# A change to a kernel

A Trainium2 kernel in raw Bass. Each change is traced through the code before it is run; then its result is given, and at the end why.

## The inputs

From the reference program:

~~~python
kernel_name = 'mk_decoder_preln_d1_seqx_r8_3325a3'
~~~

The reference program's inputs, by name, type and shape:

~~~text
x: float32 [4, 256, 256]
ctx_512: float32 [4, 256, 64]
mask_SxS2_bk1: bool [256, 256]
mask_BxS2_bf0: bool [4, 256]
L0_attn_q_w: float32 [256, 256]
L0_attn_q_b: float32 [256]
L0_attn_k_w: float32 [256, 256]
L0_attn_k_b: float32 [256]
L0_attn_v_w: float32 [256, 256]
L0_attn_v_b: float32 [256]
L0_attn_o_w: float32 [256, 256]
L0_attn_o_b: float32 [256]
L0_xattn_Wq: float32 [64, 64]
L0_xattn_bq: float32 [64]
L0_xattn_Wk: float32 [64, 64]
L0_xattn_bk: float32 [64]
L0_ffn_SU_ug: float32 [256]
L0_ffn_SU_dp: float32 [1024]
L0_ffn_Wscale_ug: float32 [2048]
L0_ffn_Wscale_dp: float32 [256]
L0_ffn_W_up: float32 [1024, 256]
L0_ffn_W_gate: float32 [1024, 256]
L0_ffn_W_down: float32 [256, 1024]
~~~

## The kernel

This version passes the check below. Parts that the changes do not touch are left out, as marked.

~~~python
import concourse.bass as bass
import numpy as np
from concourse import mybir
from contextlib import ExitStack
F32 = mybir.dt.float32
F32R = mybir.dt.float32r
BF16 = mybir.dt.bfloat16
U8 = mybir.dt.uint8
I32 = mybir.dt.int32
ALU = mybir.AluOpType
ACT = mybir.ActivationFunctionType
P = 128
BATCH, SEQ, HID = 4, 256, 256
CTX = 64
CTX1 = CTX + 1
HD = 16
HPB = P // HD
INTER = 1024
TOK = BATCH * SEQ
TILES = TOK // P
ST = SEQ // P
FB = HID // P
JB = INTER // P
WDP = 2
WDB = JB // WDP
STAGES = (JB - 1).bit_length()
CHUNK = 512
LN_EPS = 1e-5
Z_EPS = 1e-6
BANKS = 8
WARM, WARM_MORE = 8, 2
MASKED = 3.0e35
HIGHEST = 1.0e20
SW = P + HPB
X_AT = P + 2 * CTX1
RING = 4
ALONE = 2
PAIR = slice(ALONE, BATCH)
ROW_HI, ROW_LO, ROW_ONE, BIAS_ROWS = 0, 32, 64, 65
V_SUG, V_SUD, V_WSUG, V_COLS = 0, 2, 10, 26
K_COLS, Q_COLS = slice(0, HID), slice(HID, 2 * HID)
U_COLS = (slice(SEQ, 2 * SEQ), slice(2 * SEQ, 4 * SEQ))
UG_ORDER = (0, 2, 1, 3)
PASSES = ((0, 1, 0), (0, 0, 0), (1, 1, 0), (1, 0, 0), (0, 0, 1), (1, 0, 1))
X_PASSES = ((0, 0, 0), (1, 0, 0), (0, 1, 0), (1, 1, 0), (0, 0, 1), (1, 0, 1))
HEAD = (("mx", 0), ("u", 0), ("T1", 0), ("u", 1), ("K", 0), ("V", 0), ("Q", 0), ("T1", 1), ("SC", 0),
        ("ST", 0), ("K", 1), ("NUM", 0), ("V", 1), ("T1", 2), ("AT", 0), ("Q", 1), ("OUT", 0), ("ST", 1),
        ("K", 2), ("NUM", 1), ("V", 2), ("SC", 2), ("T1", 3), ("SC", 3), ("AT", 1), ("Q", 2), ("OUT", 1),
        ("ST", 2), ("SC", 1), ("T3", 0), ("K", 3), ("XH", 0), ("V", 3), ("Q", 3), ("NUM", 2), ("ST", 3),)
SIDE = {(0, 3): (("WD", 0), ("WD", 1), ("T3", 1), ("AT", 2),), (0, 4): (("WD", 2),),
        (0, 5): (("WD", 3), ("XH", 1), ("OUT", 2),), (0, 6): (("NUM", 3),), (0, JB): (("AT", 3),),
        (0, JB + 1): (("OUT", 3),), (1, 1): (("T3", 2),), (1, 6): (("T3", 3),), (1, 7): (("XH", 2),),
        (1, JB + 1): (("XH", 3),)}
def hadamard(n):
    h = np.ones((1, 1), np.float32)
    while h.shape[0] < n:
        h = np.block([[h, h], [h, -h]])
    return h.astype(np.float32)
def banks_of(group, i):
    return [(group, i, t) for t in range(2)] if group in ("NUM", "Y", "GG") else [(group, i, 0)]
def schedule():
    order = [g for name, i in HEAD for g in banks_of(name, i)]
    for b in range(ALONE):
        for j in range(JB):
            order += [("GU", JB * b + j, 0)]
            order += [g for name, i in SIDE.get((b, j), ()) for g in banks_of(name, i)]
        order += banks_of("Y", b)
        order += [g for j in (JB, JB + 1, JB + 2) for name, i in SIDE.get((b, j), ()) for g in banks_of(name, i)]
    for j in range(JB):
        order += banks_of("GG", j)
        order += [g for name, i in SIDE.get((ALONE, j), ()) for g in banks_of(name, i)]
    for b in range(ALONE, BATCH):
        order += banks_of("Y", b)
    return [g for g in order if g not in (("SC", 0, 0), ("SC", 1, 0))]
def decoder_kernel(nc, x_first, x, ctx_t, w_qkv, bias, w_o, w_ug, w_d, vec, row, row_wsd, mask, const, out):
    bank_of, turn_of = {}, {}
    for n, group in enumerate(schedule()):
        bank_of[group], turn_of[group] = n % (BANKS - 1), n // (BANKS - 1)
    for b in range(ST):
        bank_of["SC", b, 0], turn_of["SC", b, 0] = BANKS - 1, b
    stack = ExitStack()
    with stack:
        def sb(name, shape, dt=F32):
            return stack.enter_context(nc.sbuf_tensor(name, shape, dt))
        def sem(name):
            return stack.enter_context(nc.semaphore(name))
# ... lines 87 to 90 left out
        wqkv = watt[:, 0:6 * FB * HID].rearrange("p (l c f o) -> p l c f o", l=2, c=3, f=FB)
        wo = watt[:, 6 * FB * HID:].rearrange("p (l f o) -> p l f o", l=2, f=FB)
        mx = sb("mx", [CTX1, CTX1])
# ... lines 94 to 96 left out
        bias_r = sb("bias_r", [BIAS_ROWS, 2 * HID], F32R)
        ones = sb("ones", [BIAS_ROWS, HID], F32R)
# ... lines 99 to 110 left out
        neg1 = sb("neg1", [P, 1])
# ... lines 112 to 114 left out
        xT = sb("xT", [P, 2, 2, FB, SEQ], F32R)
        eq = sb("eq", [P, FB * SEQ])
        ek = sb("ek", [P, ST * HID])
# ... lines 118 to 120 left out
        kp = sb("kp", [P, 2, ST, HID])
        vx = sb("vx", [P, 2, ST * FB, SW])
# ... lines 123 to 154 left out
        qkv_raw = wd_b[:, 0:FB * 3, :].rearrange("p (c f) o -> p c f o", c=3)
        bias_raw = kvs[0:BIAS_ROWS, :, :].rearrange("p b e -> p (b e)")[:, 0:2 * HID]
        bytes_of = score[:, :, :].rearrange("p b s -> p (b s)").bitcast(U8)
        msum = bytes_of[:, 0:TILES * SEQ].rearrange("p (b i s) -> p b i s", b=BATCH, i=ST)
        mkey = bytes_of[:, TILES * SEQ:(TILES + BATCH) * SEQ].rearrange("p (b s) -> p b s", b=BATCH)
        mss = bytes_of[:, (TILES + BATCH) * SEQ:(TILES + BATCH + ST) * SEQ].rearrange("p (i s) -> p i s", i=ST)
        masks = bytes_of[:, TILES * SEQ:(TILES + BATCH + ST) * SEQ]
        bank = [stack.enter_context(nc.psum_tensor(f"bank{i}", [P, 512], F32)) for i in range(BANKS)]
        full = [sem(f"bank_full{i}") for i in range(BANKS)]
        read = [sem(f"bank_read{i}") for i in range(BANKS)]
        probs = bank[BANKS - 1]
        def B(name, i, t=0):
            return bank[bank_of[name, i, t]]
        def wait_full(eng, name, i, t=0):
            eng.wait_ge(full[bank_of[name, i, t]], turn_of[name, i, t] + 1)
        def read_of(name, i, t=0):
            return read[bank_of[name, i, t]]
        def wait_read(eng, name, i, t=0):
            eng.wait_ge(read[bank_of[name, i, t]], turn_of[name, i, t] + 1)
        loads = "x0 x1 x2 cst wk wv wq ctx bias vec row wsd mask wo wd ug0 ug1 ug2 ug3".split()
        ld = {n: sem("ld_" + n) for n in loads}
        st_out = [sem(f"st_out{t}") for t in range(TILES)]
        names = ("fills junk bias_zero ones "
                 "stats1 aggr1 nmean1 eps1 rstd1 xn1 nmr1 stats2 aggr2 eps2 rstd2 stats3 aggr3 nmean3 eps3 rstd3 nmr3 xn3 "
                 "w_hi w_lo0 w_lo1 w_lo2 bias_hi bias ctx_hi ctx_lo u_first u_hi wo_hi wo_lo msum mbias xb had_ready sc_up "
                 "ug_hi ug_lo fly pre_hi pre_lo wd wd_hi "
                 "xT_hi ek eq z_eps z_inv at_hi "
                 "sx logit prob rsum x2 "
                 "sug_neg mix_in mix_out mix_lo1 mix_lo2 mix_lo3 x3_hi xh_hi sg h_hi h_lo y_low h_hi2 h_lo2").split()
        s = {n: sem("s_" + n) for n in names}
        block = stack.enter_context(nc.Block())
        @block.sync
        def _(sp):
            sp.dma_start(first[:, 0:X_AT + ST * HID], x_first).then_inc(ld["x0"], 16)
            sp.dma_start(ctxT, ctx_t).then_inc(ld["ctx"], 16)
            sp.dma_start(qkv_raw[:, 0], w_qkv[0]).then_inc(ld["wk"], 16)
            sp.dma_start(qkv_raw[:, 1], w_qkv[1]).then_inc(ld["wv"], 16)
            sp.dma_start(xs[:, ST:2 * ST, :], x[0]).then_inc(ld["x1"], 16)
            sp.dma_start(qkv_raw[:, 2], w_qkv[2]).then_inc(ld["wq"], 16)
            sp.dma_start(masks, mask).then_inc(ld["mask"], 16)
            sp.dma_start(cst[:, :], const).then_inc(ld["cst"], 16)
            sp.dma_start(xs[:, 2 * ST:, :].rearrange("p (b i) d -> p b (i d)", b=BATCH - 2), x[1:].rearrange("b p i d -> p b (i d)")).then_inc(ld["x2"], 16)
            sp.dma_start(wd_a[:, :, :], w_d).then_inc(ld["wd"], 16)
            sp.dma_start(rows[:, 0:2, :], row).then_inc(ld["row"], 16)
            sp.dma_start(wo_raw, w_o).then_inc(ld["wo"], 16)
            sp.dma_start(vecs[:, :], vec).then_inc(ld["vec"], 16)
            for n, c in enumerate(UG_ORDER):
                if n == 2:
                    sp.wait_ge(s["ctx_lo"], 2)
                    wait_full(sp, "SC", 0)
                sp.dma_start(stage[n], w_ug[c]).then_inc(ld[f"ug{n}"], 16)
            sp.dma_start(rows[:, 2, :], row_wsd).then_inc(ld["wsd"], 16)
            for t in range(TILES):
                wait_read(sp, "Y", t // ST, t % ST)
                sp.dma_start(out[:, t, :], xs[:, t, :]).then_inc(st_out[t], 16)
            for t in range(TILES):
                sp.wait_ge(st_out[t], 16)
        @block.gpsimd
        def _(pool):
            g = nc.gpsimd
            def rstd_of(n, b):
                two = slice(2 * b, 2 * b + 2)
                pool.wait_ge(s[f"aggr{n}"], 2 * b + 2)
                g.tensor_scalar(veps[:, n - 1, two], mv[:, n - 1, two, 1], LN_EPS, 1.0, ALU.add, ALU.mult).then_inc(s[f"eps{n}"], 1)
                pool.wait_ge(s[f"eps{n}"], b + 1)
                g.tensor_tensor(rstd[:, n - 1, two], veps[:, n - 1, two], mhalf[:, 0:2], ALU.pow).then_inc(s[f"rstd{n}"], 1)
            def shift_of(n, b):
                two = slice(2 * b, 2 * b + 2)
                pool.wait_ge(s[f"rstd{n}"], b + 1)
                pool.wait_ge(s[f"nmean{n}"], b if n == 1 else b + 1)
                g.tensor_tensor(nmr[:, n - 1, two], nmean[:, n - 1, two], rstd[:, n - 1, two], ALU.mult).then_inc(s[f"nmr{n}"], 1)
            def ctx_lo(c):
                cols = U_COLS[c]
                pool.wait_ge(s["ctx_hi"], c + 1)
                g.tensor_tensor(ctxr[:, 1, cols], ctxT[:, cols], ctxr[:, 0, cols].bitcast(F32), ALU.subtract)\
                    .then_inc(s["ctx_lo"], 1)
            def w_lo(c):
                pool.wait_ge(s["w_hi"], c + 1)
                g.tensor_tensor(wqkv[:, 1, c], qkv_raw[:, c], wqkv[:, 0, c].bitcast(F32), ALU.subtract).then_inc(s[f"w_lo{c}"], 1)
            def wo_lo():
                pool.wait_ge(s["wo_hi"], 1)
                g.tensor_tensor(wo[:, 1, :, :], wo_raw, wo[:, 0, :, :].bitcast(F32), ALU.subtract).then_inc(s["wo_lo"], 1)
            def scale_up():
                pool.wait_ge(ld["vec"], 16)
                g.tensor_tensor(sc_up[:, :], vecs[:, V_WSUG:V_WSUG + JB], vecs[:, V_SUD:V_SUD + JB], ALU.mult).then_inc(s["sc_up"], 1)
            def mask_sum():
                pool.wait_ge(ld["mask"], 16)
                both, keys = msum.bitcast(I32), mkey.bitcast(I32)
                for i in range(ST):
                    g.tensor_tensor(both[:, :, i, :], mss[:, i:i + 1, :].bitcast(I32).to_broadcast([P, BATCH, SEQ // 4]),
                                    keys, ALU.add).then_inc(s["msum"], 1)
            def add_ob(b):
                if b == 0:
                    pool.wait_ge(ld["row"], 16)
                pool.wait_ge(s["xn1"], 2 * b + 2)
                two = slice(2 * b, 2 * b + 2)
                g.tensor_tensor(xs[:, two, :], xs[:, two, :], rows[:, 0:1, :].to_broadcast([P, ST, HID]), ALU.add)\
                    .then_inc(s["xb"], 1)
# ... lines 253 to 263 left out
            def ug_lo(n):
                c = UG_ORDER[n]
                pool.wait_ge(s["ug_hi"], n + 1)
                g.tensor_tensor(wug[:, 1, :, c * CHUNK:(c + 1) * CHUNK], stage[n],
                                wug[:, 0, :, c * CHUNK:(c + 1) * CHUNK].bitcast(F32), ALU.subtract).then_inc(s["ug_lo"], 1)
            def x3_lo(b):
                pool.wait_ge(s["x3_hi"], b + 1)
                g.tensor_tensor(x3T[:, b % 2, 1, :, :], mix[:, :, :], x3T[:, b % 2, 0, :, :].bitcast(F32), ALU.subtract)\
                    .then_inc(s[f"mix_lo{b}"], 1)
            def h_lo(n):
                pool.wait_ge(s["h_hi"], n + 1)
                g.tensor_tensor(hs[:, 1, n % JB, :], sg[:, n % RING, :], hs[:, 0, n % JB, :].bitcast(F32), ALU.subtract)\
                    .then_inc(s["h_lo"], 1)
            def h_lo_pair(j):
                for i, b in enumerate(range(ALONE, BATCH)):
                    pool.wait_ge(s["h_hi2"], 2 * j + i + 1)
                    g.tensor_tensor(hs_of[b][:, 1, j, :], sg2[:, j % RING, i, :], hs_of[b][:, 0, j, :].bitcast(F32),
                                    ALU.subtract).then_inc(s["h_lo2"], 1)
# ... lines 282 to 347 left out
        def _(act):
# ... lines 349 to 353 left out
            def table(function, n):
                a.activation(table_in[:, n:n + 1], neg1[:, :], function)
            def one_rows():
                a.mul(ones[:, :], neg1[0:BIAS_ROWS, :].to_broadcast([BIAS_ROWS, HID]), -1.0).then_inc(s["ones"], 1)
            def negate_mean(n, b):
                two = slice(2 * b, 2 * b + 2)
                act.wait_ge(s[f"aggr{n}"], 2 * b + 2)
                a.mul(nmean[:, n - 1, two], mv[:, n - 1, two, 0], -1.0).then_inc(s[f"nmean{n}"], 1)
            def ctx_hi(c):
                cols = U_COLS[c]
                act.wait_ge(ld["ctx"], 16)
                a.copy(ctxr[:, 0, cols], ctxT[:, cols]).then_inc(s["ctx_hi"], 1)
            def mask_bias():
                act.wait_ge(s["msum"], 2)
                a.mul(mbias[:, :, :].rearrange("p t s -> p (t s)"), bytes_of[:, 0:TILES * SEQ], MASKED).then_inc(s["mbias"], 1)
            def mx_copy():
                wait_full(act, "mx", 0)
                a.mul(mx[:, :], B("mx", 0)[0:CTX1, 0:CTX1], -float(CTX) ** -0.5).then_inc(read_of("mx", 0), 1)
            def u_copy():
                wait_full(act, "u", 0)
                a.copy(u_first, B("u", 0)[0:CTX1, 0:SEQ]).then_inc(s["u_first"], 1)
            def u_hi(c):
                wait_full(act, "u", c)
                cols = U_COLS[c]
                a.copy(ux[:, 0, cols], B("u", c)[0:CTX1, cols.start - c * 512:cols.stop - c * 512]).then_inc(s["u_hi"], 1)
            def wo_hi():
                act.wait_ge(ld["wo"], 16)
                a.copy(wo[:, 0, :, :], wo_raw).then_inc(s["wo_hi"], 1)
            def w_hi(name, c):
                act.wait_ge(ld[name], 16)
                a.copy(wqkv[:, 0, c], qkv_raw[:, c]).then_inc(s["w_hi"], 1)
            def bias_hi(cols):
                act.wait_ge(ld["bias"], 16)
                a.copy(bias_r[:, cols], bias_raw[:, cols]).then_inc(s["bias_hi"], 1)
            def normalise(n, b, into):
                act.wait_ge(s[f"nmr{n}"], b if n == 1 else b + 1)
                if b >= 2:
                    wait_full(act, "T1" if n == 1 else "T3", b - 2)
                if n == 3 and b == 0:
                    act.wait_ge(s["ug_lo"], 1)
                for i in range(ST):
                    t = ST * b + i
                    a.activation(into[:, b % 2, i, :], xs[:, t, :], ACT.Identity, bias=nmr[:, n - 1, t:t + 1],
                                 scale=rstd[:, n - 1, t:t + 1]).then_inc(s[f"xn{n}"], 1)
            def xT_hi(b):
                wait_full(act, "T1", b)
                if b >= 2:
                    wait_full(act, "Q", b - 2)
                a.copy(xT[:, b % 2, 0, :, :].rearrange("p f s -> p (f s)"), B("T1", b)[:, :]).then_inc(s["xT_hi"], 1)
            def score_evac(b):
                wait_full(act, "SC", b)
                a.copy(score[:, b - ST, :], B("SC", b)[:, :]).then_inc(read_of("SC", b), 1)
            def exp_k(b):
                wait_full(act, "K", b)
                if b:
                    wait_read(act, "K", b - 1)
                a.activation(ek[:, :], B("K", b)[:, :], ACT.Exp, bias=neg1[:, :]).then_inc(s["ek"], 1)
            def exp_q(b):
                wait_full(act, "Q", b)
                if b:
                    wait_read(act, "Q", b - 1)
                else:
                    wait_full(act, "SC", 0)
                a.activation(eq[:, :], B("Q", b)[:, :], ACT.Exp, bias=neg1[:, :]).then_inc(s["eq"], 1)
            def at_hi(b):
                wait_full(act, "AT", b)
                if b:
                    wait_full(act, "OUT", b - 1)
                a.copy(aT[:, 0, :, :].rearrange("p g s -> p (g s)"), B("AT", b)[:, :]).then_inc(s["at_hi"], 1)
            def hadamards():
                act.wait_ge(ld["cst"], 16)
                act.wait_ge(ld["vec"], 16)
                for k in range(FB):
                    a.activation(had_x[:, k, :], had, ACT.Copy, scale=vecs[:, V_SUG + k:V_SUG + k + 1]).then_inc(s["had_ready"], 1)
                act.wait_ge(s["had_ready"], 2)
                a.mul(had_x[:, 2, :], had_x[:, 1, :].bitcast(F32), -1.0)
                a.copy(had_d[:, :], had).then_inc(s["had_ready"], 1)
            def ug_hi(n):
                c = UG_ORDER[n]
                act.wait_ge(ld[f"ug{n}"], 16)
                a.copy(wug[:, 0, :, c * CHUNK:(c + 1) * CHUNK], stage[n]).then_inc(s["ug_hi"], 1)
            def prob(b):
                act.wait_ge(s["logit"], 2 * b + 2)
                for t in range(ST * b, ST * b + ST):
                    i = t % ST
                    a.activation(probs[:, i * SEQ:(i + 1) * SEQ], probs[:, i * SEQ:(i + 1) * SEQ], ACT.Exp, bias=low[:, t:t + 1], scale=-1.0,
                                 accum_out=row_sum[:, t:t + 1]).then_inc(s["prob"], 1)
            def negate_sug():
                act.wait_ge(ld["vec"], 16)
                a.mul(sug_neg[:, :], vecs[:, V_SUG + 1:V_SUG + 2], -1.0).then_inc(s["sug_neg"], 1)
            def mix_in(b):
                wait_full(act, "T3", b)
                if b >= 2:
                    act.wait_ge(s[f"mix_lo{b - 1}"], 1)
                else:
                    wait_read(act, "K", BATCH - 1)
                a.activation(mix[:, 0, :], B("T3", b)[:, 0:SEQ], ACT.Copy, scale=vecs[:, V_SUG:V_SUG + 1]).then_inc(s["mix_in"], 1)
            def x3_hi(b):
                if b == 0:
                    wait_full(act, "T3", b)
                else:
                    wait_read(act, "T3", b)
                if b >= 2:
                    wait_full(act, "XH", b - 2)
                src = mix[:, :, :].rearrange("p f s -> p (f s)") if b else B("T3", b)[:, :]
                a.copy(x3T[:, b % 2, 0, :, :].rearrange("p f s -> p (f s)"), src).then_inc(s["x3_hi"], 1)
            def xh_hi(b):
                wait_full(act, "XH", b)
                if b >= 2:
                    wait_full(act, "WD", WDB - 1)
                a.mul(xh[b][:, 0, :, :].rearrange("p f s -> p (f s)"), B("XH", b)[:, :], float(HID) ** -0.5)\
                    .then_inc(s["xh_hi"], 1)
            def pre_hi(n):
                part = slice(n * JB // 2, (n + 1) * JB // 2)
                act.wait_ge(s["fly"], 2 * STAGES)
                if n:
                    wait_full(act, "Q", BATCH - 1)
                a.copy(pre[n][:, 0, :, :], wd_b[:, part, :]).then_inc(s["pre_hi"], 1)
            def wd_hi(n):
                act.wait_ge(s["wd"], n + 1)
                a.mul(wdh[:, 0, WDP * n:WDP * (n + 1), :].rearrange("p j o -> p (j o)"), B("WD", n)[:, :],
                      float(INTER) ** -0.5).then_inc(s["wd_hi"], 1)
# ... lines 476 to 484 left out
            def h_hi(n):
                wait_read(act, "GU", n)
                if n == 0:
                    wait_full(act, "SC", 1)
                if n % JB == 0 and n:
                    wait_full(act, "Y", n // JB - 1, 1)
                a.copy(hs[:, 0, n % JB, :], sg[:, n % RING, :]).then_inc(s["h_hi"], 1)
            def silu_pair(j):
                wait_full(act, "GG", j, 0)
                if j >= RING:
                    act.wait_ge(s["h_lo2"], 2 * (j - RING) + 2)
                a.activation(sg2[:, j % RING, :, :].rearrange("p b s -> p (b s)"), B("GG", j, 0)[:, :], ACT.Silu,
                             scale=vecs[:, V_WSUG + JB + j:V_WSUG + JB + j + 1]).then_inc(read_of("GG", j, 0), 1)
            def h_hi_pair(j):
                wait_read(act, "GG", j, 1)
                if j == 0:
                    wait_full(act, "Y", ALONE - 1, 1)
                for i, b in enumerate(range(ALONE, BATCH)):
                    a.copy(hs_of[b][:, 0, j, :], sg2[:, j % RING, i, :]).then_inc(s["h_hi2"], 1)
            mx_copy()
            one_rows()
            w_hi('wk', 0)
            bias_hi(K_COLS)
            xT_hi(0)
            w_hi('wv', 1)
            bias_hi(Q_COLS)
            u_hi(0)
            w_hi('wq', 2)
            u_hi(1)
            exp_k(0)
            u_copy()
            negate_mean(1, 1)
# ... lines 517 to 627 left out
        def _(dve):
            v = nc.vector
            def ln_stats(n, b):
                two = slice(2 * b, 2 * b + 2)
                for t in range(2 * b, 2 * b + 2):
                    if n == 3:
                        dve.wait_ge(s["x2"], t + 1)
                    if n == 1:
                        dve.wait_ge(ld[f"x{min(b, 2)}"], 16)
                    v.bn_stats(st[:, n - 1, t, :], xs[:, t, :]).then_inc(s[f"stats{n}"], 1)
                for t in range(2 * b, 2 * b + 2):
                    dve.wait_ge(s[f"stats{n}"], t + 1)
                    v.bn_aggr(mv[:, n - 1, t, :], st[:, n - 1, t, :]).then_inc(s[f"aggr{n}"], 1)
            def normalise1(b):
                dve.wait_ge(s["rstd1"], b + 1)
                for t in range(ST * b, ST * b + ST):
                    v.tensor_scalar(xn[:, b % 2, t % ST, :], xs[:, t, :], mv[:, 0, t, 0:1], rstd[:, 0, t:t + 1],
                                    ALU.subtract, ALU.mult).then_inc(s["xn1"], 1)
            def bias_lo(n, cols):
                low_row = slice(ROW_LO, ROW_LO + 1)
                dve.wait_ge(s["bias_hi"], n + 1)
                v.tensor_tensor(bias_r[low_row, cols], bias_raw[low_row, cols], bias_r[low_row, cols].bitcast(F32), ALU.subtract)\
                    .then_inc(s["bias"], 1)
            def u_lo(c):
                dve.wait_ge(s["u_hi"], c + 1)
                cols = U_COLS[c]
                if c == 0:
                    dve.wait_ge(s["u_first"], 1)
                v.tensor_tensor(ux[:, 1, cols], B("u", c)[0:CTX1, cols.start - c * 512:cols.stop - c * 512],
                                ux[:, 0, cols].bitcast(F32), ALU.subtract).then_inc(read_of("u", c), 1)
            def wo_lo():
                dve.wait_ge(s["wo_hi"], 1)
                v.tensor_tensor(wo[:, 1, :, :], wo_raw, wo[:, 0, :, :].bitcast(F32), ALU.subtract).then_inc(s["wo_lo"], 1)
            def at_lo(b):
                dve.wait_ge(s["at_hi"], b + 1)
                v.tensor_tensor(aT[:, 1, :, :].rearrange("p g s -> p (g s)"), B("AT", b)[:, :],
                                aT[:, 0, :, :].rearrange("p g s -> p (g s)").bitcast(F32), ALU.subtract)\
                    .then_inc(read_of("AT", b), 1)
            def w_lo(c):
                dve.wait_ge(s["w_hi"], c + 1)
                v.tensor_tensor(wqkv[:, 1, c], qkv_raw[:, c], wqkv[:, 0, c].bitcast(F32), ALU.subtract).then_inc(s[f"w_lo{c}"], 1)
            def xT_lo(b):
                dve.wait_ge(s["xT_hi"], b + 1)
                v.tensor_tensor(xT[:, b % 2, 1, :, :].rearrange("p f s -> p (f s)"), B("T1", b)[:, :],
                                xT[:, b % 2, 0, :, :].rearrange("p f s -> p (f s)").bitcast(F32), ALU.subtract)\
                    .then_inc(read_of("T1", b), 1)
            def elu_k(b):
                dve.wait_ge(s["ek"], b + 1)
                if b >= 2:
                    wait_full(dve, "ST", b - 2)
                v.scalar_tensor_tensor(kp[:, b % 2, :, :].rearrange("p i d -> p (i d)"), ek[:, :], 1.0, B("K", b)[:, :],
                                       ALU.min, ALU.max).then_inc(read_of("K", b), 1)
            def v_add(b):
                wait_full(dve, "V", b)
                if b == 0:
                    dve.wait_ge(s["fills"], 2)
                    dve.wait_ge(ld["row"], 16)
                if b >= 2:
                    wait_full(dve, "ST", b - 2)
                v.tensor_tensor(vx[:, b % 2, :, 0:P].rearrange("p (i g) e -> p i g e", i=ST),
                                B("V", b)[:, :].rearrange("p (i g e) -> p i g e", i=ST, g=FB),
                                rows[:, 1:2, :].rearrange("p i (g e) -> p i g e", g=FB).to_broadcast([P, ST, FB, P]),
                                ALU.add).then_inc(read_of("V", b), 1)
            def elu_q(b):
                dve.wait_ge(s["eq"], b + 1)
                if b >= 2:
                    wait_full(dve, "NUM", b - 2, ST - 1)
                v.scalar_tensor_tensor(qT[:, b % 2, :, :], eq[:, :].rearrange("p (m s) -> p m s", m=FB), 1.0,
                                       B("Q", b)[:, :].rearrange("p (m s) -> p m s", m=FB),
                                       ALU.min, ALU.max).then_inc(read_of("Q", b), 1)
            def diagonal(b):
                wait_full(dve, "ST", b)
                v.tensor_tensor(kvs[:, b, :], B("ST", b)[:, 0:FB * SW], diag_mask, ALU.mult).then_inc(read_of("ST", b), 1)
            def num_of(b, i):
                return B("NUM", b, i)[:, 0:FB * SW].rearrange("p (g e) -> p g e", g=FB)
            def attend(b):
                for i in range(ST):
                    wait_full(dve, "NUM", b, i)
                    v.tensor_scalar(ze[:, b % 2, i, :].rearrange("p (g h) -> p g h", g=FB), num_of(b, i)[:, :, P:SW], Z_EPS, None,
                                    ALU.add).then_inc(s["z_eps"], 1)
                dve.wait_ge(s["z_eps"], 2 * b + 2)
                v.reciprocal(zi[:, b % 2, :, :], ze[:, b % 2, :, :]).then_inc(s["z_inv"], 1)
                dve.wait_ge(s["z_inv"], b + 1)
                if b >= 2:
                    wait_full(dve, "AT", b - 2)
                for i in range(ST):
                    v.tensor_tensor(at[:, b % 2, i, :].rearrange("p (g h d) -> p g h d", g=FB, d=HD),
                                    num_of(b, i)[:, :, 0:P].rearrange("p g (h d) -> p g h d", d=HD),
                                    zi[:, b % 2, i, :].rearrange("p (g h) -> p g h", g=FB).unsqueeze(3)
                                    .to_broadcast([P, FB, HPB, HD]), ALU.mult).then_inc(read_of("NUM", b, i), 1)
            def add_attn(b):
                wait_full(dve, "OUT", b)
                dve.wait_ge(s["xb"], b + 1)
                two = slice(2 * b, 2 * b + 2)
                v.tensor_tensor(xs[:, two, :], B("OUT", b)[:, :].rearrange("p (t d) -> p t d", t=ST), xs[:, two, :],
                                ALU.add).then_inc(read_of("OUT", b), 1)
                wait_read(dve, "OUT", b)
# ... lines 725 to 746 left out
            def softmax(b):
                two = slice(2 * b, 2 * b + 2)
                dve.wait_ge(s["prob"], 2 * b + 2)
                v.reciprocal(rsum[:, two], row_sum[:, two]).then_inc(s["rsum"], 1)
                dve.wait_ge(s["rsum"], b + 1)
                for t in range(2 * b, 2 * b + 2):
                    v.scalar_tensor_tensor(xs[:, t, :], probs[:, t % ST * SEQ:(t % ST + 1) * SEQ], rsum[:, t:t + 1], xs[:, t, :],
                                           ALU.mult, ALU.add).then_inc(s["x2"], 1)
# ... lines 755 to 758 left out
                v.scalar_tensor_tensor(mix[:, 1, :], B("T3", b)[:, SEQ:2 * SEQ], sug_neg[:, 0:1], mix[:, 0, :], ALU.mult, ALU.add)\
                    .then_inc(s["mix_out"], 1)
                v.scalar_tensor_tensor(mix[:, 0, :], B("T3", b)[:, SEQ:2 * SEQ], vecs[:, V_SUG + 1:V_SUG + 2], mix[:, 0, :],
                                       ALU.mult, ALU.add).then_inc(read_of("T3", b), 1)
# ... lines 763 to 768 left out
                v.tensor_tensor(x3T[:, b % 2, 1, :, :].rearrange("p f s -> p (f s)"), B("T3", b)[:, :],
                                x3T[:, b % 2, 0, :, :].rearrange("p f s -> p (f s)").bitcast(F32), ALU.subtract)\
                    .then_inc(read_of("T3", b), 1)
            def xh_lo(b):
                dve.wait_ge(s["xh_hi"], b + 1)
                v.scalar_tensor_tensor(xh[b][:, 1, :, :].rearrange("p f s -> p (f s)"), B("XH", b)[:, :], float(HID) ** -0.5,
                                       xh[b][:, 0, :, :].rearrange("p f s -> p (f s)").bitcast(F32), ALU.mult, ALU.subtract)\
                    .then_inc(read_of("XH", b), 1)
            def ctx_lo(c):
                cols = U_COLS[c]
                dve.wait_ge(s["ctx_hi"], c + 1)
                v.tensor_tensor(ctxr[:, 1, cols], ctxT[:, cols], ctxr[:, 0, cols].bitcast(F32), ALU.subtract)\
                    .then_inc(s["ctx_lo"], 1)
            def add_ob(b):
                if b == 0:
                    dve.wait_ge(ld["row"], 16)
                dve.wait_ge(s["xn1"], 2 * b + 2)
                two = slice(2 * b, 2 * b + 2)
                v.tensor_tensor(xs[:, two, :], xs[:, two, :], rows[:, 0:1, :].to_broadcast([P, ST, HID]), ALU.add)\
                    .then_inc(s["xb"], 1)
            def scale_up():
                dve.wait_ge(ld["vec"], 16)
                v.tensor_tensor(sc_up[:, :], vecs[:, V_WSUG:V_WSUG + JB], vecs[:, V_SUD:V_SUD + JB], ALU.mult).then_inc(s["sc_up"], 1)
            def pre_lo(n):
                part = slice(n * JB // 2, (n + 1) * JB // 2)
                dve.wait_ge(s["pre_hi"], n + 1)
                v.tensor_tensor(pre[n][:, 1, :, :], wd_b[:, part, :], pre[n][:, 0, :, :].bitcast(F32), ALU.subtract)\
                    .then_inc(s["pre_lo"], 1)
            def wd_scale(n):
                wait_full(dve, "WD", n)
                if n == 0:
                    dve.wait_ge(ld["wsd"], 16)
                w = B("WD", n)[:, :].rearrange("p (j o) -> p j o", o=HID)
                v.tensor_tensor(w, w, rows[:, 2:3, :].to_broadcast([P, WDP, HID]), ALU.mult).then_inc(s["wd"], 1)
            def wd_lo(n):
                dve.wait_ge(s["wd_hi"], n + 1)
                two = slice(WDP * n, WDP * (n + 1))
                v.scalar_tensor_tensor(wdh[:, 1, two, :].rearrange("p j o -> p (j o)"), B("WD", n)[:, :], float(INTER) ** -0.5,
                                       wdh[:, 0, two, :].rearrange("p j o -> p (j o)").bitcast(F32), ALU.mult, ALU.subtract)\
                    .then_inc(read_of("WD", n), 1)
            def hidden(n):
                dve.wait_ge(s["sg"], n + 1)
                if n == 0:
                    dve.wait_ge(s["sc_up"], 1)
                j = n % JB
                v.scalar_tensor_tensor(sg[:, n % RING, :], B("GU", n)[:, SEQ:2 * SEQ], sc_up[:, j:j + 1], sg[:, n % RING, :],
                                       ALU.mult, ALU.mult).then_inc(read_of("GU", n), 1)
            def hidden_pair(j):
                wait_full(dve, "GG", j, 1)
                wait_read(dve, "GG", j, 0)
                both = sg2[:, j % RING, :, :].rearrange("p b s -> p (b s)")
                v.scalar_tensor_tensor(both, B("GG", j, 1)[:, :], sc_up[:, j:j + 1], both, ALU.mult, ALU.mult)\
                    .then_inc(read_of("GG", j, 1), 1)
            def add_y(b):
                for i in range(ST):
                    t = ST * b + i
                    wait_full(dve, "Y", b, i)
                    if t < TILES - 1:
                        v.tensor_tensor(xs[:, t, :], B("Y", b, i)[:, HID:2 * HID], xs[:, t, :], ALU.add).then_inc(s["y_low"], 1)
                        dve.wait_ge(s["y_low"], t + 1)
                    v.tensor_tensor(xs[:, t, :], B("Y", b, i)[:, 0:HID], xs[:, t, :], ALU.add).then_inc(read_of("Y", b, i), 1)
            v.memset(bias_raw, 0.0).then_inc(s['bias_zero'], 1)
            ln_stats(1, 0)
            normalise1(0)
            w_lo(0)
            bias_lo(0, K_COLS)
            xT_lo(0)
            w_lo(1)
            ln_stats(1, 1)
            bias_lo(1, Q_COLS)
            w_lo(2)
            ln_stats(1, 2)
            u_lo(0)
            u_lo(1)
# ... lines 843 to 860 left out
            diagonal(1)
            times_score(0)
            logits(0)
            attend(1)
            elu_k(2)
            softmax(0)
            ln_stats(3, 0)
            at_lo(1)
            v_add(2)
            xT_lo(3)
            add_attn(1)
            ln_stats(2, 1)
            times_score(1)
            x3_lo(0)
            logits(1)
# ... lines 876 to 944 left out
            add_y(2)
            add_y(3)
        @block.tensor
        def _(pe):
            mm = nc.tensor.matmul
            def take(name, i, t=0):
                if turn_of[name, i, t]:
                    pe.wait_ge(read_of(name, i, t), turn_of[name, i, t])
                return B(name, i, t)
            def done(ins, name, i, t=0):
                ins.then_inc(full[bank_of[name, i, t]], 1)
            def warm(n):
                for _ in range(n):
                    mm(bank[BANKS - 1][:, :], junk[:, 0:P], junk, start=True, stop=True)
            def weights_product(_):
                dst = take("mx", 0)
                pe.wait_ge(ld["x0"], 16)
                done(mm(dst[0:CTX1, 0:CTX1], wx[:, CTX1:2 * CTX1], wx[:, 0:CTX1], start=True, stop=True), "mx", 0)
                warm(WARM_MORE)
            def project(c):
                if c == 0:
                    wait_read(pe, "mx", 0)
                    pe.wait_ge(ld["ctx"], 16)
                dst = take("u", c)
                done(mm(dst[0:CTX1, :], mx[:, :], ctxT[:, c * 512:(c + 1) * 512], start=True, stop=True), "u", c)
            def scores(b):
                if b == 0:
                    pe.wait_ge(s["u_first"], 1)
# ... lines 973 to 986 left out
            def turn(name, b, src):
                dst = take(name, b)
                for i in range(ST):
                    if name != "AT":
                        pe.wait_ge(s["xn" + name[1]], ST * b + i + 1)
                    for f in range(FB):
                        ins = nc.tensor.transpose(dst[:, f * SEQ + i * P:f * SEQ + (i + 1) * P], src[:, b % 2, i, f * P:(f + 1) * P],
                                                  ident)
                done(ins, name, b)
            def turn1(b):
                turn("T1", b, xn)
            def turn3(b):
                turn("T3", b, xn3)
            def kv_proj(name, b, c):
                dst = take(name, b)
                pe.wait_ge(s["xT_hi"], b + 1)
                if b == 0:
                    pe.wait_ge(s["w_hi"], c + 1)
                for i in range(ST):
                    into = dst[:, i * HID:(i + 1) * HID]
                    for n, (k, wa, xb) in enumerate(X_PASSES):
                        if b == 0 and i == 0 and wa:
                            pe.wait_ge(s[f"w_lo{c}"], 1)
                        if i == 0 and xb:
                            wait_read(pe, "T1", b)
                        ins = mm(into, xT[:, b % 2, xb, k, i * P:(i + 1) * P], wqkv[:, wa, c, k, :], start=(n == 0),
                                 stop=(name == "V" and n == len(X_PASSES) - 1))
                    if name == "K":
                        if b == 0 and i == 0:
                            pe.wait_ge(s["bias"], 1)
                            pe.wait_ge(s["ones"], 1)
                        ins = mm(into, ones[:, 0:P], bias_r[:, K_COLS], start=False, stop=True)
                done(ins, name, b)
            def k_proj(b):
                kv_proj("K", b, 0)
            def v_proj(b):
                kv_proj("V", b, 1)
            def q_proj(b):
                dst = take("Q", b)
                if b == 0:
                    pe.wait_ge(s["w_lo2"], 1)
                    pe.wait_ge(s["bias"], 2)
                wait_read(pe, "T1", b)
                for m in range(FB):
                    into = dst[:, m * SEQ:(m + 1) * SEQ]
                    for n, (k, wa, xb) in enumerate(PASSES):
                        mm(into, wqkv[:, wa, 2, k, m * P:(m + 1) * P], xT[:, b % 2, xb, k, :], start=(n == 0), stop=False)
                    ins = mm(into, bias_r[:, HID + m * P:HID + (m + 1) * P], ones[:, :], start=False, stop=True)
                done(ins, "Q", b)
            def state(b):
                wait_read(pe, "K", b)
                wait_read(pe, "V", b)
                dst = take("ST", b)
                for g in range(FB):
                    for i in range(ST):
                        ins = mm(dst[:, g * SW:(g + 1) * SW], kp[:, b % 2, i, g * P:(g + 1) * P], vx[:, b % 2, i * FB + g, :],
                                 start=(i == 0), stop=(i == ST - 1))
                done(ins, "ST", b)
# ... lines 1045 to 1053 left out
            def turn_at(b):
                for i in range(ST):
                    wait_read(pe, "NUM", b, i)
                turn("AT", b, at)
            def o_proj(b):
# ... lines 1059 to 1069 left out
            def w_down(n):
                pe.wait_ge(s["pre_lo"], n // 2 + 1)
                dst = take("WD", n)
                for part in range(2):
                    ins = mm(dst[:, :], had_d[:, :], pre[n // 2][:, part, WDP * (n % 2):WDP * (n % 2 + 1), :].rearrange("p n o -> p (n o)"),
                             start=(part == 0), stop=(part == 1))
                done(ins, "WD", n)
# ... lines 1077 to 1120 left out
            def high_products(dst, b, i, j):
                mm(dst[:, :].rearrange("p (l o) -> p l o", l=2), hs_of[b][:, 0, j, i * P:(i + 1) * P], wdh[:, :, j, :],
                   start=(j == 0), stop=(j == JB - 1))
            def low_product(dst, b, i, j):
                return mm(dst[:, 0:HID], hs_of[b][:, 1, j, i * P:(i + 1) * P], wdh[:, 0, j, :], start=False, stop=(j == JB - 1),
                          skip_group_check=True)
            def block_products(dst, b, i, j):
                for n, (wa, hb) in enumerate(((1, 0), (0, 0), (0, 1))):
                    ins = mm(dst[:, 0:HID], hs_of[b][:, hb, j, i * P:(i + 1) * P], wdh[:, wa, j, :],
                             start=(j == 0 and n == 0), stop=(j == JB - 1 and n == 2))
                return ins
# ... lines 1132 to 1182 left out
                for j in range(JB):
                    ins = low_product(dst[0], b, 0, j)
                done(ins, "Y", b, 0)
                for j in range(JB):
                    ins = block_products(dst[1], b, 1, j)
                done(ins, "Y", b, 1)
            steps = {"mx": weights_product, "u": project, "T1": turn1, "SC": scores, "K": k_proj, "V": v_proj, "Q": q_proj,
                     "ST": state, "NUM": numerator, "AT": turn_at, "OUT": o_proj, "T3": turn3, "XH": hadamard_x, "WD": w_down}
            pe.wait_ge(s["junk"], 1)
            warm(WARM)
            for name, i in HEAD:
                steps[name](i)
            for b in range(ALONE):
# ... lines 1196 to 1205 left out
def kernel(**inputs):
# ... lines 1207 to 1209 left out
    def blocks(w):
        return w.reshape(-1, P, w.shape[-1]).transpose(1, 0, 2)
    def columns(w):
        return w.reshape(-1, P).T
# ... lines 1214 to 1217 left out
    arrays = {
# ... lines 1219 to 1227 left out
        "row": np.tile(np.stack([a["L0_attn_o_b"], a["L0_attn_v_b"]]), (P, 1, 1)),
        "row_wsd": np.tile(a["L0_ffn_Wscale_dp"], (P, 1)),
        "mask": np.concatenate([np.tile(a["mask_BxS2_bf0"].reshape(1, -1), (P, 1)), blocks(a["mask_SxS2_bk1"]).reshape(P, -1)], 1),
# ... lines 1231 to 1234 left out
    for name, arr in arrays.items():
        arr = np.ascontiguousarray(arr)
        sent[f"in_{name}"] = arr
        args.append(nc.dram_tensor(f"in_{name}", arr.shape, mybir.dt.from_np(arr.dtype), kind="ExternalInput").ap())
    args.append(nc.dram_tensor("out_0", (P, TILES, HID), F32, kind="ExternalOutput").ap())
# ... lines 1240 to 1243 left out
~~~

## The check

Each version is built for the chip and then run in the instruction-level simulator with its race detector on. The run must end, and the outputs must be finite and agree with the reference within bounds. A version can fail by a data race, a semaphore race, a deadlock, NaN or inf, wrong values, a read of memory that it has not written, or a refusal by the build. The simulator fills memory that was never written with NaN and refuses most reads of bytes that still belong to an earlier tile.

## Change 1, to the kernel above

~~~diff
--- before.py
+++ after.py
@@ -43,10 +43,10 @@
 UG_ORDER = (0, 2, 1, 3)
 PASSES = ((0, 1, 0), (0, 0, 0), (1, 1, 0), (1, 0, 0), (0, 0, 1), (1, 0, 1))
 X_PASSES = ((0, 0, 0), (1, 0, 0), (0, 1, 0), (1, 1, 0), (0, 0, 1), (1, 0, 1))
-HEAD = (("mx", 0), ("u", 0), ("T1", 0), ("u", 1), ("K", 0), ("V", 0), ("Q", 0), ("T1", 1), ("SC", 0),
-        ("ST", 0), ("K", 1), ("NUM", 0), ("V", 1), ("T1", 2), ("AT", 0), ("Q", 1), ("OUT", 0), ("ST", 1),
-        ("K", 2), ("NUM", 1), ("V", 2), ("SC", 2), ("T1", 3), ("SC", 3), ("AT", 1), ("Q", 2), ("OUT", 1),
-        ("ST", 2), ("SC", 1), ("T3", 0), ("K", 3), ("XH", 0), ("V", 3), ("Q", 3), ("NUM", 2), ("ST", 3),)
+HEAD = (("mx", 0), ("u", 0), ("T1", 0), ("u", 1), ("KV", 0), ("Q", 0), ("T1", 1), ("SC", 0),
+        ("ST", 0), ("KV", 1), ("NUM", 0), ("T1", 2), ("AT", 0), ("Q", 1), ("OUT", 0), ("ST", 1),
+        ("KV", 2), ("NUM", 1), ("SC", 2), ("T1", 3), ("SC", 3), ("AT", 1), ("Q", 2), ("OUT", 1),
+        ("ST", 2), ("SC", 1), ("T3", 0), ("XH", 0), ("KV", 3), ("Q", 3), ("NUM", 2), ("ST", 3),)
 SIDE = {(0, 3): (("WD", 0), ("WD", 1), ("T3", 1), ("AT", 2),), (0, 4): (("WD", 2),),
         (0, 5): (("WD", 3), ("XH", 1), ("OUT", 2),), (0, 6): (("NUM", 3),), (0, JB): (("AT", 3),),
         (0, JB + 1): (("OUT", 3),), (1, 1): (("T3", 2),), (1, 6): (("T3", 3),), (1, 7): (("XH", 2),),
@@ -57,7 +57,7 @@
         h = np.block([[h, h], [h, -h]])
     return h.astype(np.float32)
 def banks_of(group, i):
-    return [(group, i, t) for t in range(2)] if group in ("NUM", "Y", "GG") else [(group, i, 0)]
+    return [(group, i, t) for t in range(2)] if group in ("NUM", "Y", "GG", "KV") else [(group, i, 0)]
 def schedule():
     order = [g for name, i in HEAD for g in banks_of(name, i)]
     for b in range(ALONE):
@@ -159,12 +159,17 @@
         mkey = bytes_of[:, TILES * SEQ:(TILES + BATCH) * SEQ].rearrange("p (b s) -> p b s", b=BATCH)
         mss = bytes_of[:, (TILES + BATCH) * SEQ:(TILES + BATCH + ST) * SEQ].rearrange("p (i s) -> p i s", i=ST)
         masks = bytes_of[:, TILES * SEQ:(TILES + BATCH + ST) * SEQ]
-        bank = [stack.enter_context(nc.psum_tensor(f"bank{i}", [P, 512], F32)) for i in range(BANKS)]
+        psum = stack.enter_context(nc.psum_tensor("bank", [P, BANKS, 512], F32))
+        bank = [psum[:, i, :] for i in range(BANKS)]
         full = [sem(f"bank_full{i}") for i in range(BANKS)]
         read = [sem(f"bank_read{i}") for i in range(BANKS)]
         probs = bank[BANKS - 1]
         def B(name, i, t=0):
             return bank[bank_of[name, i, t]]
+        def both(i, c):
+            first_bank = bank_of["KV", i, 0]
+            assert bank_of["KV", i, 1] == first_bank + 1
+            return psum[:, first_bank:first_bank + 2, c * HID:(c + 1) * HID]
         def wait_full(eng, name, i, t=0):
             eng.wait_ge(full[bank_of[name, i, t]], turn_of[name, i, t] + 1)
         def read_of(name, i, t=0):
@@ -178,7 +183,7 @@
                  "stats1 aggr1 nmean1 eps1 rstd1 xn1 nmr1 stats2 aggr2 eps2 rstd2 stats3 aggr3 nmean3 eps3 rstd3 nmr3 xn3 "
                  "w_hi w_lo0 w_lo1 w_lo2 bias_hi bias ctx_hi ctx_lo u_first u_hi wo_hi wo_lo msum mbias xb had_ready sc_up "
                  "ug_hi ug_lo fly pre_hi pre_lo wd wd_hi "
-                 "xT_hi ek eq z_eps z_inv at_hi "
+                 "xT_hi ek kp eq z_eps z_inv at_hi "
                  "sx logit prob rsum x2 "
                  "sug_neg mix_in mix_out mix_lo1 mix_lo2 mix_lo3 x3_hi xh_hi sg h_hi h_lo y_low h_hi2 h_lo2").split()
         s = {n: sem("s_" + n) for n in names}
@@ -186,8 +191,8 @@
         @block.sync
         def _(sp):
             sp.dma_start(first[:, 0:X_AT + ST * HID], x_first).then_inc(ld["x0"], 16)
+            sp.dma_start(qkv_raw[:, 0], w_qkv[0]).then_inc(ld["wk"], 16)
             sp.dma_start(ctxT, ctx_t).then_inc(ld["ctx"], 16)
-            sp.dma_start(qkv_raw[:, 0], w_qkv[0]).then_inc(ld["wk"], 16)
             sp.dma_start(qkv_raw[:, 1], w_qkv[1]).then_inc(ld["wv"], 16)
             sp.dma_start(xs[:, ST:2 * ST, :], x[0]).then_inc(ld["x1"], 16)
             sp.dma_start(qkv_raw[:, 2], w_qkv[2]).then_inc(ld["wq"], 16)
@@ -404,10 +409,11 @@
                 wait_full(act, "SC", b)
                 a.copy(score[:, b - ST, :], B("SC", b)[:, :]).then_inc(read_of("SC", b), 1)
             def exp_k(b):
-                wait_full(act, "K", b)
+                for i in range(ST):
+                    wait_full(act, "KV", b, i)
                 if b:
-                    wait_read(act, "K", b - 1)
-                a.activation(ek[:, :], B("K", b)[:, :], ACT.Exp, bias=neg1[:, :]).then_inc(s["ek"], 1)
+                    act.wait_ge(s["kp"], b)
+                a.activation(ek[:, :].rearrange("p (i d) -> p i d", i=ST), both(b, 0), ACT.Exp, bias=neg1[:, :]).then_inc(s["ek"], 1)
             def exp_q(b):
                 wait_full(act, "Q", b)
                 if b:
@@ -446,7 +452,7 @@
                 if b >= 2:
                     act.wait_ge(s[f"mix_lo{b - 1}"], 1)
                 else:
-                    wait_read(act, "K", BATCH - 1)
+                    act.wait_ge(s["kp"], BATCH)
                 a.activation(mix[:, 0, :], B("T3", b)[:, 0:SEQ], ACT.Copy, scale=vecs[:, V_SUG:V_SUG + 1]).then_inc(s["mix_in"], 1)
             def x3_hi(b):
                 if b == 0:
@@ -501,13 +507,13 @@
                     wait_full(act, "Y", ALONE - 1, 1)
                 for i, b in enumerate(range(ALONE, BATCH)):
                     a.copy(hs_of[b][:, 0, j, :], sg2[:, j % RING, i, :]).then_inc(s["h_hi2"], 1)
+            w_hi('wk', 0)
             mx_copy()
             one_rows()
-            w_hi('wk', 0)
             bias_hi(K_COLS)
+            bias_hi(Q_COLS)
+            w_hi('wv', 1)
             xT_hi(0)
-            w_hi('wv', 1)
-            bias_hi(Q_COLS)
             u_hi(0)
             w_hi('wq', 2)
             u_hi(1)
@@ -675,19 +681,20 @@
                 dve.wait_ge(s["ek"], b + 1)
                 if b >= 2:
                     wait_full(dve, "ST", b - 2)
-                v.scalar_tensor_tensor(kp[:, b % 2, :, :].rearrange("p i d -> p (i d)"), ek[:, :], 1.0, B("K", b)[:, :],
-                                       ALU.min, ALU.max).then_inc(read_of("K", b), 1)
+                v.scalar_tensor_tensor(kp[:, b % 2, :, :], ek[:, :].rearrange("p (i d) -> p i d", i=ST), 1.0, both(b, 0),
+                                       ALU.min, ALU.max).then_inc(s["kp"], 1)
             def v_add(b):
-                wait_full(dve, "V", b)
+                for i in range(ST):
+                    wait_full(dve, "KV", b, i)
                 if b == 0:
                     dve.wait_ge(s["fills"], 2)
                     dve.wait_ge(ld["row"], 16)
                 if b >= 2:
                     wait_full(dve, "ST", b - 2)
                 v.tensor_tensor(vx[:, b % 2, :, 0:P].rearrange("p (i g) e -> p i g e", i=ST),
-                                B("V", b)[:, :].rearrange("p (i g e) -> p i g e", i=ST, g=FB),
+                                both(b, 1).rearrange("p i (g e) -> p i g e", g=FB),
                                 rows[:, 1:2, :].rearrange("p i (g e) -> p i g e", g=FB).to_broadcast([P, ST, FB, P]),
-                                ALU.add).then_inc(read_of("V", b), 1)
+                                ALU.add).then_inc(read_of("KV", b, 0), 1).then_inc(read_of("KV", b, 1), 1)
             def elu_q(b):
                 dve.wait_ge(s["eq"], b + 1)
                 if b >= 2:
@@ -832,8 +839,8 @@
             normalise1(0)
             w_lo(0)
             bias_lo(0, K_COLS)
+            w_lo(1)
             xT_lo(0)
-            w_lo(1)
             ln_stats(1, 1)
             bias_lo(1, Q_COLS)
             w_lo(2)
@@ -997,30 +1004,24 @@
                 turn("T1", b, xn)
             def turn3(b):
                 turn("T3", b, xn3)
-            def kv_proj(name, b, c):
-                dst = take(name, b)
+            def kv_proj(b):
                 pe.wait_ge(s["xT_hi"], b + 1)
                 if b == 0:
-                    pe.wait_ge(s["w_hi"], c + 1)
-                for i in range(ST):
-                    into = dst[:, i * HID:(i + 1) * HID]
+                    pe.wait_ge(s["w_hi"], 2)
+                for i in range(ST):
+                    dst = take("KV", b, i)
                     for n, (k, wa, xb) in enumerate(X_PASSES):
                         if b == 0 and i == 0 and wa:
-                            pe.wait_ge(s[f"w_lo{c}"], 1)
+                            pe.wait_ge(s["w_lo0"], 1)
+                            pe.wait_ge(s["w_lo1"], 1)
                         if i == 0 and xb:
                             wait_read(pe, "T1", b)
-                        ins = mm(into, xT[:, b % 2, xb, k, i * P:(i + 1) * P], wqkv[:, wa, c, k, :], start=(n == 0),
-                                 stop=(name == "V" and n == len(X_PASSES) - 1))
-                    if name == "K":
-                        if b == 0 and i == 0:
-                            pe.wait_ge(s["bias"], 1)
-                            pe.wait_ge(s["ones"], 1)
-                        ins = mm(into, ones[:, 0:P], bias_r[:, K_COLS], start=False, stop=True)
-                done(ins, name, b)
-            def k_proj(b):
-                kv_proj("K", b, 0)
-            def v_proj(b):
-                kv_proj("V", b, 1)
+                        mm(dst.rearrange("p (c o) -> p c o", c=2), xT[:, b % 2, xb, k, i * P:(i + 1) * P],
+                           wqkv[:, wa, 0:2, k, :], start=(n == 0), stop=(n == len(X_PASSES) - 1))
+                    if b == 0 and i == 0:
+                        pe.wait_ge(s["bias"], 1)
+                        pe.wait_ge(s["ones"], 1)
+                    done(mm(dst[:, 0:HID], ones[:, 0:P], bias_r[:, K_COLS], start=False, stop=True, skip_group_check=True), "KV", b, i)
             def q_proj(b):
                 dst = take("Q", b)
                 if b == 0:
@@ -1034,8 +1035,8 @@
                     ins = mm(into, bias_r[:, HID + m * P:HID + (m + 1) * P], ones[:, :], start=False, stop=True)
                 done(ins, "Q", b)
             def state(b):
-                wait_read(pe, "K", b)
-                wait_read(pe, "V", b)
+                pe.wait_ge(s["kp"], b + 1)
+                wait_read(pe, "KV", b, 0)
                 dst = take("ST", b)
                 for g in range(FB):
                     for i in range(ST):
@@ -1186,7 +1187,7 @@
                 for j in range(JB):
                     ins = block_products(dst[1], b, 1, j)
                 done(ins, "Y", b, 1)
-            steps = {"mx": weights_product, "u": project, "T1": turn1, "SC": scores, "K": k_proj, "V": v_proj, "Q": q_proj,
+            steps = {"mx": weights_product, "u": project, "T1": turn1, "SC": scores, "KV": kv_proj, "Q": q_proj,
                      "ST": state, "NUM": numerator, "AT": turn_at, "OUT": o_proj, "T3": turn3, "XH": hadamard_x, "WD": w_down}
             pe.wait_ge(s["junk"], 1)
             warm(WARM)
~~~

### Trace

1. The diff, hunk by hunk.
- `HEAD`: each K and V pair becomes one `("KV", b)`. KV2 now precedes NUM1 whole, and XH0 precedes KV3.
- `banks_of`: "KV" takes two banks.
- PSUM: one `psum` tensor of [P, 8, 512]; `bank[i]` becomes a view of it. `both(i, c)` views two neighbouring banks and asserts that they are neighbours.
- A new semaphore, `kp`.
- sync: the `wk` load moves before `ctx`.
- ACT: `exp_k` waits on both KV banks and on `kp`. `mix_in` waits `kp` >= 4. The start-up order changes.
- DVE: `elu_k` increments `kp` only. `v_add` increments the read semaphores of both KV banks. `w_lo(1)` moves before `xT_lo(0)`.
- PE: `kv_proj` issues 512-column products, then a bias product on columns 0:256. `state` and `steps` follow.

2. Bank numbers, with SC0 and SC1 dropped and n % 7 giving the bank: mx0 0, u0 1, T1_0 2, u1 3, KV0 4 and 5, Q0 6, T1_1 7, ST0 8, KV1 9 and 10, NUM0 11 and 12, T1_2 13, AT0 14, Q1 15, OUT0 16, ST1 17, KV2 18 and 19, NUM1 20 and 21, SC2 22, T1_3 23, SC3 24, AT1 25, Q2 26, OUT1 27, ST2 28, T3_0 29, XH0 30, KV3 31 and 32, Q3 33, NUM2 34 and 35, ST3 36. The KV pairs fall on banks (4,5), (2,3), (4,5), (3,4), so the assert in `both` holds four times. The total stays 37, so later groups keep their numbers.

3. Is the PSUM tensor legal? It is 8 × 2 KiB = 16 KiB per partition, exactly the size the Trainium skill's PSUM page gives. Each matmul writes one bank of 512 fp32. Only ACT and DVE reads span two banks, and the skill's advanced-details page says trn2 allows one instruction to read several banks. Closed.

4. Does the bias product still accumulate? For each i, `start=(n == 0)` opens the bank and six products set the bits of all 512 columns. The bias product has `start=False` and lands on columns 0:256, whose bits are set, so it adds. The skill says that `last_mm` has no observable effect, so the earlier `stop` does not close anything on the chip. The operands are `wqkv[:, wa, 0:2, k, :]`, [P, 2, 256], and an output view of the same shape. Closed.

5. Are the weights written before their reads? PE waits `w_hi` >= 2, raised by `w_hi('wk', 0)` and `w_hi('wv', 1)` in that order. The first `wa` = 1 product waits `w_lo0` and `w_lo1`. Low xT products wait for the read of T1. `bias` >= 1 and `ones` >= 1 stand before the bias product. Closed.

6. Does the start-up stall? ACT runs `w_hi('wk')` (needs a load only), `mx_copy`, `one_rows`, both `bias_hi`, `w_hi('wv')`, `xT_hi(0)`. DVE runs `w_lo(0)`, `bias_lo(0)`, `w_lo(1)`, `xT_lo(0)`. `w_lo(1)` needs `w_hi` = 2, which ACT reaches before `xT_hi(0)`. `one_rows` still follows `mx_copy`. There is no cycle in the printed part.

7. Do ACT and DVE read the KV banks together? For the KV banks, `v_add(b)` waits only on full. For b = 2 the printed DVE order has `elu_k(2)` earlier, and that waits `ek` >= 3, so `exp_k(2)` has ended. The DVE orders for the other batches are left out. `ek` itself is protected by `act.wait_ge(s["kp"], b)`.

8. `v_add` chains two `then_inc` calls on one instruction. The Trainium skill does not say whether an instruction carries two increments, so this stays a small risk of refusal and not a finding.

9. Who now releases the KV banks? Before the change K and V released separately: `elu_k` released K's bank and `v_add` released V's. Now only `v_add(b)` raises the read semaphores of both banks, while `elu_k` raises `kp`. Anything that follows a KV bank must therefore wait for `v_add`.
- KV0, banks 4 and 5: next are NUM0_0 and NUM0_1. They stand behind `state(0)`, which already needs the read of KV0.
- KV1, banks 2 and 3: next are OUT0 and ST1. The place of `v_add(1)` is left out.
- KV2, banks 4 and 5: next are AT1 (25 % 7 = 4) and Q2 (26 % 7 = 5).

10. Does AT1 reach its bank? `turn_at(1)` calls `turn("AT", 1, at)`, whose first line is `take(name, b)`. `turn_of["AT", 1, 0]` is 25 // 7 = 3, so PE waits `read[4]` >= 3. The increments of `read[4]` before AT1 are `v_add(0)` for KV0_0 (n = 4), `attend(0)` for NUM0_0 (n = 11) and `v_add(2)` for KV2_0 (n = 18). PE cannot start AT1 before `v_add(2)`.

11. Where is `v_add(2)` on DVE? The printed and unchanged run reads `attend(1)`, `elu_k(2)`, `softmax(0)`, `ln_stats(3, 0)`, `at_lo(1)`, `v_add(2)`. `at_lo(1)` begins with `dve.wait_ge(s["at_hi"], b + 1)`, so it waits for `at_hi` = 2. On ACT, `at_hi(1)` begins with `wait_full(act, "AT", b)`, full of bank 4 at 4, which only `done(ins, "AT", 1)` on PE gives.
The chain is: DVE at `at_lo(1)` waits for ACT's `at_hi(1)`, which waits for PE's AT1, which waits for `read[4]` = 3 from `v_add(2)`, which is queued behind `at_lo(1)` on DVE.

12. Could another increment break this cycle? Each group raises its read semaphore once, and the fourth increment of `read[4]` belongs to `at_lo(1)` itself. An earlier second `v_add(2)` in the omitted DVE lines is not credible, since it would also have counted V2 twice. No DVE order is changed there by the diff.
In the old numbering V2 was n = 21 on bank 0, and K2 at n = 18 held bank 4. `elu_k(2)` released bank 4 before `at_lo(1)`, so the same DVE order closed.

13. Remaining places. XH0 before KV3 asks ACT to issue `x3_hi(0)` before `exp_k(3)`; those lines are left out. `mix_in(1)` with `kp` >= 4 is met by `elu_k(3)`. `state` reading only KV,0 is enough, since one instruction raises both.

14. Weighing. The three-engine cycle of steps 10 to 12 is met on every schedule, from printed lines alone. The double increment and the hidden orders are only possible faults. The forecast is that PE, ACT and DVE stop at AT1 and the kernel never ends.

Verdict before the run: it deadlocks (chance of passing: 3 in 100).

### Result

The version was refused by the build.

~~~text
AssertionError: I-653: 2 semaphore updates (bank_read4, bank_read5) on one instruction; bass accepts 1. The compiler would reject bank_read5. Put bank_read5 on a later instruction.
  line 1241, in kernel: decoder_kernel(nc, *args)
  line 633, in decoder_kernel: @block.vector
  line 851, in _: v_add(0)
  line 697, in v_add: ALU.add).then_inc(read_of("KV", b, 0), 1).then_inc(read_of("KV", b, 1), 1)
~~~

## Trying a fix

The message stops at `v_add(0)`: its one `tensor_tensor` carries increments of `bank_read4` and `bank_read5`, the banks of KV0, and such a compute instruction may carry one. Change 1 chained them because `both(b, 1)` spans two banks; step 8 held this only as a risk. One add per bank gives each increment its own instruction and keeps both releases tied to real reads. `state` then waits for both, since bank 0's release no longer covers the second add.
Behind it stands the cycle of steps 9 to 12: bank 4 passes from KV2 to AT1, while `at_lo(1)` precedes `v_add(2)`. Placing `v_add(2)` directly after `elu_k(2)` releases both banks after their K halves are read and before DVE waits for AT1. The other printed `then_inc` calls are single.

~~~diff
--- before.py
+++ after.py
@@ -692,8 +692,9 @@
                 if b >= 2:
                     wait_full(dve, "ST", b - 2)
-                v.tensor_tensor(vx[:, b % 2, :, 0:P].rearrange("p (i g) e -> p i g e", i=ST),
-                                both(b, 1).rearrange("p i (g e) -> p i g e", g=FB),
-                                rows[:, 1:2, :].rearrange("p i (g e) -> p i g e", g=FB).to_broadcast([P, ST, FB, P]),
-                                ALU.add).then_inc(read_of("KV", b, 0), 1).then_inc(read_of("KV", b, 1), 1)
+                for i in range(ST):
+                    v.tensor_tensor(vx[:, b % 2, i * FB:(i + 1) * FB, 0:P],
+                                    B("KV", b, i)[:, HID:2 * HID].rearrange("p (g e) -> p g e", g=FB),
+                                    rows[:, 1, :].rearrange("p (g e) -> p g e", g=FB),
+                                    ALU.add).then_inc(read_of("KV", b, i), 1)
             def elu_q(b):
                 dve.wait_ge(s["eq"], b + 1)
@@ -871,8 +872,8 @@
             attend(1)
             elu_k(2)
+            v_add(2)
             softmax(0)
             ln_stats(3, 0)
             at_lo(1)
-            v_add(2)
             xT_lo(3)
             add_attn(1)
@@ -1037,5 +1038,6 @@
             def state(b):
                 pe.wait_ge(s["kp"], b + 1)
-                wait_read(pe, "KV", b, 0)
+                for i in range(ST):
+                    wait_read(pe, "KV", b, i)
                 dst = take("ST", b)
                 for g in range(FB):
~~~

Each add now reads one bank and raises one semaphore, so every count in `turn_of` stays right. `v_add(2)` needs only KV2 and ST0, both full once `elu_k(2)` has run, so AT1 can take bank 4. The risk lies in left-out orders: `v_add(1)` must precede the wait for OUT0, and `x3_hi(0)` must precede `exp_k(3)` on ACT. A left-out use of group "K" or "V" would also fail. A pass is more likely than not. Chance of passing: 66 in 100.

The patched version passed the check.

The run confirms that the build accepts the split adds and that the patched version ends with right values, though it was not run on a chip. The left-out orders that the forecast guessed at did no harm. The patch cures the fault; `v_add` becomes two DVE instructions per batch, and the products stay 512 columns wide. Moving `v_add(2)` was not tested alone. "bank 0's release" means the read of `("KV", b, 0)`; no KV group lies on bank 0.

## Why change 1 failed

The rule comes from the builder's message: one compute instruction, such as this `tensor_tensor`, may carry one semaphore update. Before the change K and V each filled one bank, so `elu_k` and `v_add` each read one bank and raised one semaphore, and no instruction needed two updates.

The second fault was found in the trace and never reached by the refused build. A bank's release must not be queued behind a wait that needs the bank's next user. Before the change `elu_k(2)`, ahead of `at_lo(1)`, released the bank that AT1 takes.

On a chip. The build refuses this version, so no program exists and nothing reaches a chip.

The trace in hindsight. Step 8 went wrong. It saw that `v_add` "chains two `then_inc` calls on one instruction", but left it as "a small risk of refusal and not a finding". The builder's limit was not settled. The printed code gave a hint: no other visible instruction carries more than one `then_inc`. A refusal while the program is being written comes before any deadlock, so step 14's ranking and the verdict of a deadlock were also wrong.

The cycle of steps 9 to 12 holds in the printed lines, but no run showed it: the first version was refused before it could run. The patched version does not have it, since `v_add(2)` now precedes `at_lo(1)`.

Step 12 is right that K2 at n = 18 held bank 4 before, so `elu_k(2)` released it in time. The order that step 13 left open, `x3_hi(0)` against `exp_k(3)`, did not stop the patched version.

To carry over. Count the semaphore updates on each instruction, above all where a compute instruction comes to read two banks that each have a release semaphore: the message allows one on such an instruction. The work can be split so that each bank's read carries its own update, as in the patched version, or the second update can go on a later instruction, as the message says. Settle such a build limit before ranking a run-time deadlock, and still mend the deadlock that the refusal hides.
